# A change to a kernel

A Trainium2 kernel in Tile. Each change is traced through the code before it is run; then its result is given, and at the end why.

## The inputs

From the reference program:

~~~python
kernel_name = 'mk_conv_seq_d4_conv_nchw256_6ddeb5'
~~~

The reference program's inputs, by name, type and shape:

~~~text
x: float32 [16, 256, 28, 28]
L0_conv_weights: float32 [256, 256, 3, 3]
L0_conv_gamma: float32 [256]
L0_conv_beta: float32 [256]
L1_conv_a_move: float32 [256]
L1_conv_a_alpha1: float32 [256]
L1_conv_a_alpha2: float32 [256]
L1_conv_a_w: float32 [256, 256, 3, 3]
L1_conv_a_bn1: float32 [4, 256]
L1_conv_a_bn2: float32 [4, 256]
L1_conv_a_scale: float32 [256]
L1_conv_a_se_w1: float32 [32, 256]
L1_conv_a_se_b1: float32 [32]
L1_conv_a_se_w2: float32 [256, 32]
L1_conv_a_se_b2: float32 [256]
L1_conv_f_move: float32 [256]
L1_conv_f_alpha2: float32 [256]
L1_conv_f_w: float32 [256, 256]
L1_conv_f_bn1: float32 [4, 256]
L1_conv_f_bn2: float32 [4, 256]
L1_conv_f_scale: float32 [256]
L1_conv_f_se_w1: float32 [32, 256]
L1_conv_f_se_b1: float32 [32]
L1_conv_f_se_w2: float32 [256, 32]
L1_conv_f_se_b2: float32 [256]
L2_conv_w1: float32 [256, 256, 3, 3]
L2_conv_w2: float32 [256, 256, 3, 3]
L2_conv_g1: float32 [256]
L2_conv_b1: float32 [256]
L2_conv_g2: float32 [256]
L2_conv_b2: float32 [256]
L2_conv_g3: float32 [256]
L2_conv_b3: float32 [256]
L2_conv_a1: float32 [256]
L2_conv_a2: float32 [256]
L2_conv_a3: float32 [256]
L3_conv_Wq: float32 [64, 256]
L3_conv_Wk: float32 [64, 256]
L3_conv_Wv: float32 [64, 256]
L3_conv_Wp: float32 [256, 64]
~~~

## The kernel

This version passes the check below. Parts that the changes do not touch are left out, as marked.

~~~python
from contextlib import ExitStack
import concourse.bass as bass
import concourse.tile as tile
from concourse import mybir
from concourse.masks import make_identity
from concourse._compat import with_exitstack
F32 = mybir.dt.float32
FR = mybir.dt.float32r
F16 = mybir.dt.float16
BF16 = mybir.dt.bfloat16
I16 = mybir.dt.int16
I32 = mybir.dt.int32
AF = mybir.ActivationFunctionType
ALU = mybir.AluOpType
AX = mybir.AxisListType
ET = mybir.EngineType
PSUM = bass.MemoryType.PSUM
P = 128
B = 16
S = 28
N = S * S
HN = N // 2
HR = S // 2
K9 = 256 * 9
# ... lines 25 to 31 stand in the diff
NC_ = N // MC
EPS = 1e-5
PACK = 4095.0
SAFE = 3.2e6
ROUND = 1.5 * 2**23
LIMIT = 1e18
VECS = (
    ["g0", "b0", "a_move", "a_alpha1", "a_alpha2"]
# ... lines 40 to 42 left out
    + ["f_scale", "g1", "b1", "g2", "b2", "g3", "b3", "a1", "a2", "a3"]
# ... lines 44 to 49 left out
def forward(ctx: ExitStack, tc: tile.TileContext, d: dict, out: bass.AP, careful: bool):
    nc = tc.nc
    V, A, T = nc.vector, nc.scalar, nc.tensor
    const = ctx.enter_context(tc.tile_pool(name="const", bufs=1))
    wpool = ctx.enter_context(tc.tile_pool(name="wpool", bufs=1))
    small = ctx.enter_context(tc.tile_pool(name="small", bufs=3))
    xpool = ctx.enter_context(tc.tile_pool(name="xpool", bufs=1))
    dram = ctx.enter_context(tc.tile_pool(name="dram", bufs=1, space=bass.MemoryType.DRAM))
    vec = const.tile([P, len(VECS), 2], F32, name="vec")
    nc.gpsimd.dma_start(out=vec, in_=d["vecs"])
    def pv(name):
        return vec[:, VECS.index(name), :]
    ones = const.tile([P, 1], F32, name="ones")
# ... lines 63 to 69 stand in the diff
        return t
    CHUNKS = [(k, g) for g in range(3) for k in range(2)]
    rounding, unrounding = (const.tile([P, 1], F32, name=n) for n in ("rounding", "unrounding"))
    for t, c in ((rounding, ROUND), (unrounding, -ROUND)):
        nc.gpsimd.memset(t, c)
    doubts = const.tile([P, 4 * NB + 10], F32, name="doubts")
    nc.gpsimd.memset(doubts, 0.0)
    PIECE = K9 // 3
    nonzero = None if careful else const.tile([P, 18], F32, name="nonzero")
    def vtile(name):
        return const.tile([P, 2], F32, name=name)
    def tt(o, a, b, op):
        V.tensor_tensor(o, a, b, op)
        return o
    def rsqrt(name, v, half=None, beside=None):
        r, t = (const.tile(list(v.shape), F32, name=name + q) for q in ("_r", "_t"))
        A.activation(t, v, AF.Sqrt)
        if beside:
            beside()
        V.reciprocal(r, t)
        tt(t, r, r, ALU.mult)
        if half is not None:
            tt(r, r, half, ALU.mult)
        else:
            V.tensor_scalar(r, r, -0.5, None, ALU.mult)
        tt(t, t, v, ALU.mult)
        V.scalar_tensor_tensor(r, t, -3.0, r, ALU.add, ALU.mult)
        return r
    class Moments:
        def __init__(self, name, early, late, early_count):
            self.parts = const.tile([P, 2, early, 6], F32, tag="parts", name=name + "_parts")
            self.fin = const.tile([P, 2, 3 + 6 * late], F32, name=name + "_fin")
            self.mv = const.tile([P, 2, 2], F32, name=name + "_mv")
            self.early, self.count, self.name = early, float(early_count), name
        def part(self, at, k):
            return self.parts[:, k, at, :] if at < self.early else self.fin[:, k, 6 * (at - self.early) + 3:][:, 0:6]
        def gather(self):
            nc.gpsimd.memset(self.fin[:, :, 0:1], self.count)
            for k in range(2):
                V.bn_aggr(self.fin[:, k, 1:3], self.parts[:, k].rearrange("p c s -> p (c s)"))
            V.tensor_scalar(self.fin[:, :, 2:3], self.fin[:, :, 2:3], self.count, None, ALU.mult)
        def doubt(self, out):
            n = 0
            for p in (self.parts[:, 0].rearrange("p c s -> p (c s)"), self.fin[:, 0, 3:]):
# ... lines 114 to 117 left out
                nc.gpsimd.tensor_tensor(q, q, p[:, :, 0], ALU.mult)
                nc.gpsimd.tensor_tensor(q, q, p[:, :, 2], ALU.add)
                nc.gpsimd.tensor_scalar(q, q, 1.0 / SAFE, None, ALU.mult)
        def __call__(self):
# ... lines 122 to 128 stand in the diff
            tt(e, sf, sf, ALU.mult)
# ... lines 130 to 150 stand in the diff
        if sf is not None:
            tt(e, sf, sf, ALU.mult)
            V.tensor_scalar(e, e, 1e-30, 1.0 / EPS, ALU.max, ALU.mult)
            V.reciprocal(e, e)
            m, var = moments()
            v, mean = tt(v, var, e, ALU.add), lambda: m
        else:
            v, mean = moments()
        A.activation(t, v, AF.Sqrt)
        tt(gm, mean(), gamma, ALU.mult)
# ... lines 161 to 165 left out
        return gamma, tt(c, c, t, ALU.add)
# ... lines 167 to 170 left out
    def packed_weights(pool, **kw):
        return pool.tile([P, 6, 3, P], SIGNS, name="wpk", **kw)
# ... lines 173 to 175 left out
    def load_ahead(steps, n, now=True):
        for s in steps[:n] if now else ():
            s.load()
        return [lambda s=s, t=t: (s.work(), t.load() if t else None)[0] for s, t in zip(steps, steps[n:] + [None] * n)]
# ... lines 180 to 192 left out
    def weight_sums(room, src, total, at):
        parts = const.tile([P, 2, 3], F32, name=f"abs_{at}")
# ... lines 195 to 218 left out
        i, r0, rows = block
# ... lines 220 to 224 left out
    def sign_layer(pads, w, temp, room, sign, post, steps, moments, blocks, together=1):
# ... lines 226 to 229 left out
        def products(*js):
            for j in js:
                pss[j] = conv_ps()
            for n, (k, g) in enumerate(CHUNKS):
                for j, (h, r0, rows) in ((j, p) for j in js for p in pieces(blocks[j])):
                    for t in range(3):
                        r, c = divmod(3 * g + t, 3)
                        r += r0
                        T.matmul(
                            pss[j][:, n // size if careful else h, :rows * S].rearrange("p (a b) -> p a b", b=S),
                            lhsT=w[:, n, t, :], rhs=pads[:, blocks[j][0] % 2, k, r:r + rows, c:c + S],
                            start=(n % size == 0 and t == 0), stop=(n % size == size - 1 and t == 2),
                        )
# ... lines 243 to 258 left out
        late = None
        gathered = False
        with tc.manual_schedule(engines={ET.PE, ET.Activation, ET.DVE, ET.SP}):
            sign_image(0)
            for j, block in enumerate(blocks):
# ... lines 264 to 273 left out
                for p in range(len(pieces(block))):
# ... lines 275 to 277 left out
                    late = step() if step else None
# ... lines 279 to 282 left out
        assert not steps and not late
    def inner(pad, k, r0=0, r1=S):
        return pad[:, k, 1 + r0:1 + r1, 1:S + 1]
    def img(ap):
        return ap.rearrange("p (a b) -> p a b", b=S)
    def combine(name, a, f, c=0.0):
        v = vtile(name)
# ... lines 290 to 293 left out
    sf0, sf1, sf2 = vtile("sf0"), vtile("sf1"), vtile("sf2")
    w0 = packed_weights(wpool, tag="wa")
    n0d = [dram.tile([P, 2, N], I16, name=f"n0d_{b}") for b in range(B)]
    x2d = [dram.tile([P, 2, N], F32, name=f"x2d_{b}") for b in range(B)]
    x2 = [None] * B
    def room_x2(b, pool=xpool, bufs=3):
        x2[b] = pool.tile([P, 2, N], F32, tag="x2", name=f"x2_{b}", bufs=bufs)
    def load_x2(b, *room):
        room_x2(b, *room)
        nc.sync.dma_start(out=x2[b], in_=x2d[b])
    with tc.tile_pool(name="ps_conv", bufs=3, space=PSUM) as psc, \
            tc.tile_pool(name="ps_sm", bufs=2, space=PSUM) as pss:
        def conv_ps():
            return psc.tile([P, 2, 512], F32, tag="cv", name="cv")
        idle = const.tile([P, 512], BF16, name="idle")
        def keep_busy(n):
            ps = pss.tile([P, 512], F32, tag="sm", name="unused")
# ... lines 311 to 317 stand in the diff
                    xs[b] = ph.tile([P, 2, N], F32, tag="xs", name=f"xs{b}", bufs=4)
                for r0, r1 in rows:
                    n = slice(r0 * S, r1 * S)
                    nc.sync.dma_start(out=xs[b][:, :, n], in_=d["x"][b][:, :, n])
                if integers:
                    ns[b] = ph.tile([P, 2, N], I16, tag="n", name=f"n{b}", bufs=2)
                    nc.sync.dma_start(out=ns[b], in_=n0d[b])
            def sign0(b, rows, out):
                for k in range(2):
                    A.activation(out(k), img(xs[b][:, k, :])[:, rows], AF.Sign, saturate=False)
                if rows.stop == S and b + 3 < B:
                    load_x(b + 3)
            def temp(tag):
                return ph.tile([P, HN if careful else N], F32, tag=tag, name=tag, bufs=2)
            def room0(block, part):
                b, r0, rows = block
                if part:
                    return ph.tile([P, 2, HN], F32, tag="rn", name="ab", bufs=2)[:, :, :rows * S]
                if r0 == 0:
                    ns[b] = ph.tile([P, 2, N], I16, tag="n", name=f"n{b}", bufs=2)
                return ns[b][:, :, r0 * S:(r0 + rows) * S]
            signs = sign_weights(ph, w0, d["w0"], ("yu", 6), sg=("t1", 2))
            nc.gpsimd.memset(idle, 0.0)
            keep_busy(10)
            top, bottom = ((0, HR + 1),), ((HR + 1, S),)
# ... lines 343 to 345 left out
            for step in signs[1:]:
                step.load()
            load_x(1, rows=top + bottom)
            load_x(2)
# ... lines 350 to 356 stand in the diff
            fw = [ph.tile([P, 2, 256], FR, name=f"fw_{i}") for i in range(2)]
            def w1_step(k, c):
                sts, parts = [], []
                def load():
                    sts.append(xpool.tile([P, 3, 256], F32, tag="x2", name="st", bufs=3))
                    nc.sync.dma_start(out=sts[0], in_=d["w1"][k, :, c::3, :])
                def sums_of_taps():
# ... lines 364 to 370 left out
                    for u, (w, f) in enumerate(((st[:, 0, :], 1.0), (s, 0.5), (m, 0.5), (st[:, 2, :], -1.0))):
                        parts.append((w, f, *(x[:, k, c, u, :] for x in w1)))
                def high():
                    for w, f, hi, lo in parts:
                        A.activation(hi, w, AF.Copy, scale=f * UP)
                def low():
                    for w, f, hi, lo in parts:
                        V.scalar_tensor_tensor(
                            lo, w, f * UP, hi.bitcast(F32) if careful else hi, ALU.mult, ALU.subtract
                        )
                return Step(load, sums_of_taps), high, low
            def fw_step():
                sts = []
                def load():
                    sts.append(xpool.tile([P, 3, 256], F32, tag="x2", name="stf", bufs=3))
# ... lines 386 to 388 left out
            s_bn, c_bn = (const.tile([P, 4, 2], F32, name=q) for q in ("s_bn", "c_bn"))
            s1, s2, s3, s4 = (s_bn[:, i, :] for i in range(4))
            c1, c2, c3, c4 = (c_bn[:, i, :] for i in range(4))
            cc, zb2 = vtile("cc"), vtile("zb2")
            ra1, ra2, rf2, us1, ns1 = (vtile(q) for q in ("ra1", "ra2", "rf2", "us1", "ns1"))
            mix_x, mix_y, mix_c = (const.tile([P, 2, 2], F32, name=n) for n in ("mix_x", "mix_y", "mix_c"))
# ... lines 395 to 404 stand in the diff
                )
                for i, n in enumerate(("a_alpha2", "f_alpha2")):
                    nc.gpsimd.tensor_copy(doubts[:, 4 * NB + 6 + 2 * i:4 * NB + 8 + 2 * i], pv(n))
                v = const.tile([P, 4, 2], F32, name="v_bn")
                for i, bn in enumerate(bns):
                    V.tensor_scalar(v[:, 2 * i:2 * i + 2], bn[:, 3::4], EPS, None, ALU.add)
                r = rsqrt("bn", v)
                for i, bn in enumerate(bns):
                    two = slice(2 * i, 2 * i + 2)
                    tt(s_bn[:, two], bn[:, 0::4], r[:, two], ALU.mult)
# ... lines 415 to 420 stand in the diff
                V.tensor_scalar(ns1, s1, -1.0 / UP, None, ALU.mult)
                tt(zb2, c2, pv("f_move"), ALU.add)
                for g, (q, scale) in enumerate((("a", pv("a_scale")), ("f", pv("f_scale")))):
                    V.tensor_scalar(mix_x[:, g], scale, 1.0 / N, None, ALU.mult)
                    V.tensor_scalar(mix_y[:, g], scale, -1.0 / N, 1.0 / N, ALU.mult, ALU.add)
                tt(mix_c[:, 1], pv("f_scale"), c2, ALU.mult)
            def gate_weights():
                for g, q in enumerate("af"):
                    rows = slice(32 * g, 32 * g + 32)
# ... lines 430 to 434 left out
            def room_sums():
                return xpool.tile([P, PIECE], F32, tag="x2", name="sts", bufs=3)
            signs2, sums0 = sign_weights(xpool, w2a, d["w2a"], ("x2", 3), tmp=ph), weight_sums(room_sums, d["w0_rows"], sf0, 0)
            w1_steps = [w1_step(k, c) for k in range(2) for c in range(3)]
            ahead = load_ahead([t for s, *three in zip((w for w, _, _ in w1_steps), sums0, signs2) for t in (s, *three)] + [fw_step()], 2)
            steps = [constants]
            for (_, high, low), taps, add_up, sign in zip(w1_steps, ahead[0::3], ahead[1::3], ahead[2::3]):
# ... lines 442 to 446 left out
            def post0(block, ab):
                b, r0, rows = block
                for mo in range(2):
                    for h, _, m in pieces(block):
                        V.bn_stats(mom.part(first_part(block) + h, mo), ab[:, mo, h * HN:h * HN + m * S])
                if r0 + rows == S:
                    nc.gpsimd.dma_start(out=n0d[b], in_=ns[b])
                return ()
            mom = block_moments("l0", PARTS)
# ... lines 456 to 466 left out
                ps = pss.tile([64, 2], F32, tag="sm", name="hid")
# ... lines 468 to 474 left out
            vs = ph.tile([P, 2, 4, 2, HR, S + 2], FR, tag="vs", name="vs")
# ... lines 476 to 501 left out
            def enter(b, k, sc):
                x = xs[b][:, k, :]
                V.scalar_tensor_tensor(
                    x, ns[b][:, k, :], sc[:, k:k + 1], x, ALU.mult, ALU.add,
                    accum_out=sums_of(b + 1)[0][:, 0, k:k + 1],
# ... lines 507 to 519 left out
            def widen(b, u, copy=A.copy):
                if not careful:
                    v, w = (
                        t[:, b % 2, u].rearrange("p k i c -> p (k i c)") for t in (vs, vs16)
# ... lines 524 to 531 left out
            def conv(b, mo, u, ps, parts=range(2)):
                for part in parts:
                    w, v = w1[part], (vs16, vs)[part]
                    for k in range(2):
                        for c in range(3):
                            T.matmul(
                                ps.rearrange("p (a b) -> p a b", b=S),
                                lhsT=w[:, k, c, u, mo * P:(mo + 1) * P],
                                rhs=v[:, b % 2, u, k, :, c:c + S],
                                start=((part, k, c) == (0, 0, 0)),
                                stop=((part, k, c) == (1, 1, 2)),
                            )
            uvs = wpool.tile([P, 2, 2, HN], F32, tag="wa", name="uvs")
            ys, us = {}, {}
            pairs = {}
            def conv_pair(b, mo, i, u, parts=range(2)):
# ... lines 548 to 553 stand in the diff
                    for i, u in enumerate((1, 2)):
                        conv(0, 0, u, ps[:, i, :HN], (part,))
            def sum_pair_a(b, mo):
                t = temp("t1")[:, :HN]
                A.activation(
                    t, pairs[b, mo, True][:, 0, :HN], AF.Identity, bias=c1[:, mo:mo + 1], scale=us1[:, mo:mo + 1]
                )
                pairs[b, mo] = t
            def sum_pair_b(b, mo):
                ps, t = pairs.pop((b, mo, True)), pairs.pop((b, mo))
                uv = uvs[:, mo]
# ... lines 565 to 572 stand in the diff
                for i in rows:
                    V.scalar_tensor_tensor(
                        two[:, i], ps[:, i, :HN].rearrange("p (a b) -> p a b", b=S), us1[:, mo:mo + 1],
                        uv[:, i].rearrange("p (a b) -> p a b", b=S), ALU.mult, ALU.add,
                    )
            def prelu(y, alpha, beta, mo, total):
                if careful:
                    V.scalar_tensor_tensor(
                        y, relu_neg(y), beta[:, mo:mo + 1], y, ALU.mult, ALU.add, accum_out=total
                    )
                else:
                    V.scalar_tensor_tensor(y, y, pv(alpha)[:, mo:mo + 1], y, ALU.mult, ALU.max, accum_out=total)
            def prelu_y(b, mo):
                prelu(ys[b, mo], "a_alpha2", ra2, mo, sums_of(b + 1)[1][:, 0, mo:mo + 1])
            BOTH, ONE, TWO = slice(0, 2), slice(0, 1), slice(1, 2)
            def hidden_x(t, some=BOTH):
                p = small.tile([P, 2, 2], F32, tag="g0", name="g0")
                tt(p[:, some], sums_of(t)[0][:, some], mix_x[:, some], ALU.mult)
                return p
            def hidden_a(t, p, some=BOTH):
                r = small.tile([P, 2, 2], F32, tag="g1", name="g1")
# ... lines 594 to 596 left out
            def hidden_b(t, sums, some=BOTH):
                h = hidden[t % 3]
                for g, ps in list(enumerate(sums))[some]:
                    rows = slice(32 * g, 32 * g + 32)
                    A.activation(h[rows, g:g + 1], ps, AF.Relu, bias=b_1[rows])
                return h
            def gates(h, f=None, some=BOTH):
                ps = pss.tile([P, 2, 2], F32, tag="sm", name="gate")
                g = small.tile([P, 2, 2], F32, tag="gate", name="gates")
                for k in range(2):
                    T.matmul(ps[:, k, some], lhsT=w_2[:, k * P:(k + 1) * P], rhs=h[:, some], start=True, stop=True)
                A.activation(g.rearrange("p i k -> p k i")[:, :, some], ps[:, :, some], AF.Sigmoid)
                if f is not None:
                    return tt(f, g[:, 1], s_bn[:, 3], ALU.mult)
                tt(g[:, some], g[:, some], s_bn[:, 1::2][:, some], ALU.mult)
                return g
# ... lines 613 to 615 left out
            def branch1_b(b, k):
# ... lines 617 to 619 left out
                V.scalar_tensor_tensor(
                    x2[b][:, k, :], xs[b][:, k, :], bi0[:, k:k + 1], ys.pop((b, k)), ALU.add, ALU.mult,
                    accum_out=sums_of(b + 2)[0][:, 1, k:k + 1],
# ... lines 623 to 639 left out
            def unit_u(b, mo, u=None):
                m, ps = slice(mo, mo + 1), us[b, mo][:, :, :HN]
                if u is None:
                    u = full("yu", f"u{b}_{mo}", 6)
                A.activation(halves(u), ps, AF.Identity, bias=c3[:, m], scale=s3[:, m])
                us[b, mo] = u
            def unit_b(b, mo):
                prelu(us[b, mo], "f_alpha2", rf2, mo, sums_of(b + 2)[1][:, 1, mo:mo + 1])
# ... lines 648 to 658 left out
            def products(x, bias, y, out, op=ALU.add):
                V.scalar_tensor_tensor(full("rn", "product", 2), x, bias, y, op, ALU.mult, accum_out=out)
            def squares2(b, k):
                squares(x2[b][:, k, :], shift[:, k:k + 1], sum_sq[:, k, b:b + 1])
            sum_x2, sum_sq = (const.tile([P, 2, B], F32, name=q) for q in ("sum_x2", "sum_sq"))
            shift = vtile("shift")
            def iteration(b):
# ... lines 666 to 738 left out
                for late in lates:
                    late()
                if one:
                    conv1x1(b - 1)
            def last_iteration(b):
                conv_pair(b, 0, 0, 1)
                conv_pair(b, 0, 1, 2)
                for k in range(2):
                    unit_u(b - 2, k)
                prelu_y(b - 1, 1)
                for k in range(2):
                    unit_b(b - 2, k)
                sum_pair_a(b, 0)
                h = hidden_b(b, hidden_a(b, hidden_x(b)))
                conv_pair(b, 0, 0, 0)
                sum_pair_b(b, 0)
                g = gates(h)
                for k in range(2):
                    branch1_a(b - 1, k, g[:, 0])
                conv_pair(b, 0, 1, 3)
# ... lines 759 to 762 left out
                conv_pair(b, 1, 0, 1)
# ... lines 764 to 768 left out
                prelu_y(b, 0)
                conv_pair(b, 1, 1, 2)
                for k in range(2):
                    unit_u(b - 1, k)
# ... lines 773 to 786 stand in the diff
                rows_out(b, 1, (1,))
                prelu_y(b, 1)
                keep_busy(10)
                h = hidden_a(B, px, ONE)
                branch2(b - 1, 1, g[:, 1])
                return h
            sc0 = bi0 = zb1 = nbi0 = None
# ... lines 794 to 804 stand in the diff
                widen(0, 1)
                widen(0, 2, V.tensor_copy)
                nbi0 = combine("nbi0", bi0, -1.0)
                tt(mix_c[:, 0], pv("a_scale"), bi0, ALU.mult)
# ... lines 809 to 819 left out
                g = gates(hidden_b(B, h, ONE), some=ONE)
                keep_busy(14)
# ... lines 822 to 826 left out
                conv1x1(b)
                sv, su = (q[:, 1] for q in sums_of(B + 1))
                sum_vv, sum_uv, m1, v1, d1 = (vtile(q) for q in ("svv", "suv", "l1_m", "l1_v", "l1_d"))
                of_g, without_g = (const.tile([P, 2, 2], F32, name=n) for n in ("of_g", "without_g"))
# ... lines 831 to 865 stand in the diff
                    tt(t, of_g, g.unsqueeze(1).to_broadcast([P, 2, 2]), ALU.mult)
                    tt(dqg[:, 0:2], t, without_g, ALU.add)
                    tt(w, dqg[:, 0:2], dqg[:, 0::2], ALU.mult)
                    tt(v1, w[:, 1], v1, ALU.add)
                    tt(v1, v1, w[:, 0], ALU.subtract)
                    return v1, lambda: tt(m1, dqg[:, 0], shift, ALU.subtract)
                sg1, bg1 = sign_norm("l2a", moments1, pv("g1"), pv("b1"))
                for k in range(2):
                    branch2(b, k, g)
        ppool = ctx.enter_context(tc.tile_pool(name="ppool", bufs=1))
        pt = [ppool.tile([P, 2, N], F32, name=f"p_{b}") for b in range(B)]
# ... lines 877 to 883 stand in the diff
                return ph.tile([P, 2, HN], F32, tag="ab", name="ab", bufs=3)[:, :, :block[2] * S]
            keep_busy(6)
            order = [B - 3, B - 2, B - 1] + list(range(B - 3))
            def sign2(x, scale, bias, rows, out):
                for k in range(2):
                    A.activation(
                        out(k), img(x[:, k, :])[:, rows], AF.Sign,
                        bias=bias[:, k:k + 1], scale=scale[:, k:k + 1], saturate=False,
                    )
            def load_p(i):
                b = order[i]
                x2[b] = pt[b]
                nc.sync.dma_start(out=x2[b], in_=x2d[b])
            def sign2a(i, rows, out):
                sign2(x2[order[i]], sg1, bg1, rows, out)
                if rows.stop == S and i + 5 < B:
# ... lines 900 to 902 left out
            def post2(order, alpha, mom, doubt):
                if careful:
                    beta = combine(mom.name + "_beta", alpha, -1.0, 1.0)
                def post(block, ab):
                    i, r0, rows = block
                    for mo in range(2):
                        y = ab[:, mo]
                        p = pt[order[i]][:, mo, r0 * S:(r0 + rows) * S]
                        if careful:
                            r = temp("t1")[:, :rows * S]
                            A.activation(r, y, AF.Relu, scale=-1.0)
                            V.scalar_tensor_tensor(p, r, beta[:, mo:mo + 1], y, ALU.mult, ALU.add)
                        else:
                            V.scalar_tensor_tensor(p, y, alpha[:, mo:mo + 1], y, ALU.mult, ALU.max)
                        for h, _, m in pieces(block):
                            V.bn_stats(mom.part(first_part(block) + h, mo), p[:, h * HN:h * HN + m * S])
                    def square(h, m):
                        A.activation(
                            temp("t2")[:, :m * S], ab[:, 0, h * HN:h * HN + m * S], AF.Square, scale=SAFE**-0.5,
                            accum_out=doubt[:, first_part(block) + h:first_part(block) + h + 1],
                        )
                    squares = [lambda h=h, m=m: square(h, m) for h, _, m in pieces(block) if not careful]
# ... lines 925 to 930 left out
            def late_squares():
                with tc.manual_schedule(engines={ET.Activation}):
# ... lines 933 to 935 left out
            if careful:
                steps = sign_weights(xpool, w2b, d["w2b"], ("x2", 3), tmp=ph)
# ... lines 938 to 941 left out
            mom = block_moments("l2b", HALVES)
            sign_layer(fpads, w2a, temp, room2, sign2a, post2(order, pv("a1"), mom, doubts[:, 2 * NB:3 * NB]), steps, mom, HALVES)
            late_squares()
            keep_busy(30)
            sg2, bg2 = sign_norm("l2b", mom, pv("g2"), pv("b2"), sf1)
            mom = block_moments("l2c", HALVES)
            sign_layer(
                fpads, w2b, temp, room2, lambda i, rows, out: sign2(pt[i], sg2, bg2, rows, out),
# ... lines 950 to 959 stand in the diff
    nc.sync.dma_start(out=wqk, in_=d["wqk"])
    nc.sync.dma_start(out=wv, in_=d["wv"])
    for i in range(2):
        nc.sync.dma_start(out=wp[64 * i:64 * i + 64, :], in_=d["wp"])
    if careful:
        finish_to(tc, sg3, bg3, pv("a3"), pt, load_x2, x2, xd := [
            dram.tile([P, 2, N], F32, name=f"xd_{b}") for b in range(B)
        ])
        va = [const.tile([MC, NC_, P], F32, tag=f"pad{i}", name=f"va{i}") for i in range(2)]
# ... lines 969 to 972 left out
    worst = const.tile([P, 4 * B], F32, name="worst")
    nc.gpsimd.memset(worst, 0.0)
    flag = const.tile([P, 1], I32, name="flag")
    finish = (sg3, bg3, pt, x2d, x2, load_x2, idle)
    keys = [wpool.tile([P, NC_, 4, 32], F32, tag=t, name=f"keys{t}") for t in ("wa", "wa2")]
    attend_unshifted(tc, d, out, wqk, wv, wp, keys, worst, (doubts, nonzero), flag, pv, finish)
    return nc.values_load(flag[0:1, 0:1], min_val=0, max_val=P)
@with_exitstack
def finish_to(ctx, tc, sg3, bg3, alpha, x, load_x2, x2, xd):
    nc = tc.nc
    V, A = nc.vector, nc.scalar
    ph = ctx.enter_context(tc.tile_pool(name="ph3", bufs=2))
    beta = ph.tile([P, 2], F32, name="na3")
    V.tensor_scalar(beta, alpha, -1.0, 1.0, ALU.mult, ALU.add)
    for b in range(B):
        load_x2(b)
        for k in range(2):
            v, r = x[b][:, k, :], ph.tile([P, N], F32, tag="r", name="r")
            A.activation(v, v, AF.Identity, bias=bg3[:, k:k + 1], scale=sg3[:, k:k + 1])
            V.tensor_tensor(v, v, x2[b][:, k, :], ALU.add)
# ... lines 993 to 995 left out
def two_banks(pool, tag):
    return pool.tile([P, 2, 512], F32, tag=tag, name=tag)
# ... lines 998 to 1000 left out
    ps = two_banks(pool, "mi")
# ... lines 1002 to 1009 left out
def attend_unshifted(ctx, tc, d, out, wqk, wv, wp, keys, worst, doubts, flag, pv, finish):
    nc = tc.nc
    V, A, T = nc.vector, nc.scalar, nc.tensor
    sg3, bg3, x, x2d, x2, load_x2, idle = finish
    ph = ctx.enter_context(tc.tile_pool(name="ph3", bufs=1))
    pssc = ctx.enter_context(tc.tile_pool(name="ps_sc", bufs=2, space=PSUM))
    psav = ctx.enter_context(tc.tile_pool(name="ps_av", bufs=1, space=PSUM))
    psmi = ctx.enter_context(tc.tile_pool(name="ps_mi", bufs=1, space=PSUM))
    pssm = ctx.enter_context(tc.tile_pool(name="ps_sm", bufs=1, space=PSUM))
# ... lines 1019 to 1025 left out
    alpha = pv("a3")
    def buf(name, bufs, dt=F32, shape=(P, 2, HN)):
        return ph.tile(list(shape), dt, tag=name, name=name, bufs=bufs)
    def one_bank(pool, tag):
        return pool.tile([P, 512], F32, tag=tag, name=tag)
    def finish_a(b, n=slice(0, N), ks=range(2)):
        for k in ks:
            v = x[b][:, k, n]
            A.activation(v, v, AF.Identity, bias=bg3[:, k:k + 1], scale=sg3[:, k:k + 1])
        if b >= 2 and 1 in ks:
            nc.gpsimd.dma_start(out=x[b], in_=x2d[b], accum_op=ALU.add)
    def finish_b(b, n=slice(0, N), ks=range(2)):
        for k in ks:
            v = x[b][:, k, n]
            if b < 2:
                V.tensor_tensor(v, v, x2[b][:, k, n], ALU.add)
            V.scalar_tensor_tensor(v, v, alpha[:, k:k + 1], v, ALU.mult, ALU.max)
    def keep_busy(n):
        ps = one_bank(pssm, "sm")
        for _ in range(n):
            T.matmul(ps, lhsT=idle[:, 0:P], rhs=idle, start=True, stop=True)
# ... lines 1047 to 1063 left out
    def scores(b, c):
        ps = two_banks(pssc, "sc")
        chunk = keys[b % 2].rearrange("p c g i -> p c (g i)")[:, c, :]
        for h in range(2):
            rows = slice(64 * h, 64 * h + 64)
# ... lines 1069 to 1072 left out
        A.activation(e, ps[:, :, :HN], AF.Exp, scale=0.125)
    def sum_up(b, *cs):
        for c in cs:
            late, e = c > 3, es[b, c]
            if c in (1, 5):
                sums[b, late] = buf(f"sum{c}", 2)
                (V if late else nc.gpsimd).tensor_tensor(sums[b, late], es[b, c - 1], e, ALU.add)
            elif c in (2, 3, 6):
                (V if late else nc.gpsimd).tensor_tensor(sums[b, late], sums[b, late], e, ALU.add)
# ... lines 1082 to 1087 left out
    def values(b, c):
        if c == 0:
            avs[b] = one_bank(psav, "av")
        side_by_side(avs[b], va[b % 2][:, c, :], es[b, c], c == 0, c == NC_ - 1)
    os, dns = [None] * B, [None] * B
    def take_values(b, n=slice(0, HN)):
        if n.start == 0:
# ... lines 1095 to 1101 stand in the diff
    def invert(b, n=slice(0, HN)):
        V.reciprocal(os[b][1][:, n], dns[b][:, n])
    def normalize(b, n=slice(0, HN)):
        o, r = os[b]
        V.tensor_tensor(o[:, n], o[:, n], r[:, n], ALU.mult)
    def watch(b, n=slice(0, HN)):
        for j, t in enumerate((dns[b], os[b][1])):
            i = 4 * b + 2 * (n.start > 0) + j
            A.activation(buf("junk", 1, shape=(P, HN))[:, n], t[:, n], AF.Copy, accum_out=worst[:, i:i + 1])
    def project_v(b):
        ps = one_bank(pssm, "sm")
# ... lines 1113 to 1125 left out
    def project(b, mo, ps=None, n=slice(0, HN), pool=psmi):
        ps = two_banks(pool, "mi" if pool is psmi else "sc") if ps is None else ps
        apart = isinstance(ps, list)
        size = n.stop - n.start
        for h in range(2):
            rows = slice(64 * h, 64 * h + 64)
            T.matmul(
                (ps[h] if apart else ps[:, h])[:, :size], lhsT=wp[rows, mo * P:(mo + 1) * P], rhs=os[b][0][rows, n],
                start=True, stop=True,
            )
        v = halves(x[b][:, mo, :])[:, :, n]
        def add():
            if apart:
                for h in range(2):
                    V.tensor_tensor(v[:, h], ps[h][:, :size], v[:, h], ALU.add)
            else:
                V.tensor_tensor(v, ps[:, :, :size], v, ALU.add)
        return add
    w1, ok, sure, some = (ph.tile([P, 1], F32, name=n) for n in ("w1", "ok", "sure", "some"))
    def doubts_so_far():
        V.tensor_reduce(sure, doubts[0], AX.X, ALU.max)
        V.tensor_scalar(sure, sure, 1.0, None, ALU.is_le)
        V.tensor_reduce(some, doubts[1], AX.X, ALU.min)
        V.scalar_tensor_tensor(sure, some, K9 / 3.0, sure, ALU.is_ge, ALU.mult)
    def raise_flag(ps):
        V.tensor_reduce(w1, worst, AX.X, ALU.add)
        V.scalar_tensor_tensor(ok, w1, LIMIT, sure, ALU.is_le, ALU.mult)
        T.matmul(ps[0:1, 0:1], lhsT=ok, rhs=turned[:, 0, 0:1], start=True, stop=True)
        return lambda: V.tensor_scalar(flag[0:1, :], ps[0:1, 0:1], -1.0, float(P), ALU.mult, ALU.add)
    def store(b, mo=slice(0, 2), queue=nc.sync):
        queue.dma_start(out=out[b][:, mo], in_=x[b][:, mo])
    for b in range(2):
# ... lines 1158 to 1168 stand in the diff
            queries(0, h, ps[h])
            keys_to(0, 0, h, ps[h])
        finish_a(1)
        scores(0, 0)
        project_v(0)
        finish_b(1, ks=(0,))
        turn_v(0)
        finish_b(1, ks=(1,))
        V.transpose(ones.rearrange("p a i -> p (a i)"), turned.rearrange("p a i -> p (a i)"))
        for b in range(B - 1):
# ... lines 1179 to 1181 left out
            if b == 0:
                finish_a(2)
            if b > 1:
                project(b - 2, 0)()
# ... lines 1186 to 1191 left out
            ps = two_banks(psmi, "mi")
# ... lines 1193 to 1219 left out
            if b > 1:
                project(b - 2, 1)()
# ... lines 1222 to 1229 left out
        project(b - 2, 0)()
# ... lines 1231 to 1241 left out
        project(b - 2, 1)()
        store(b - 2)
        doubts_so_far()
        for mo in range(2):
            project(b - 1, mo, pool=pssc)()
        store(b - 1)
# ... lines 1248 to 1253 stand in the diff
        parts = [slice(0, HN // 2), slice(HN // 2, HN)]
        os[b] = (buf("o", 2, shape=(P, HN)), buf("r", 2, shape=(P, HN)))
# ... lines 1256 to 1282 stand in the diff
@with_exitstack
def attend_shifted(ctx, tc, d, out, wqk, wv, wp, va, xd):
    nc = tc.nc
    V, A, T = nc.vector, nc.scalar, nc.tensor
    ph = ctx.enter_context(tc.tile_pool(name="ph4", bufs=1))
    pssc = ctx.enter_context(tc.tile_pool(name="ps_sc", bufs=2, space=PSUM))
    psav = ctx.enter_context(tc.tile_pool(name="ps_av", bufs=1, space=PSUM))
    psmi = ctx.enter_context(tc.tile_pool(name="ps_mi", bufs=1, space=PSUM))
    ident = ph.tile([P, P], F32, name="ident")
    make_identity(nc, ident)
    qk = [ph.tile([65, 2, N], F32, name=f"qk{i}") for i in range(2)]
# ... lines 1294 to 1296 left out
    x2 = [None] * B
    def load(b):
        x2[b] = ph.tile([P, 2, N], F32, tag="x", name=f"x_{b}", bufs=4)
        nc.sync.dma_start(out=x2[b], in_=xd[b])
    def qkv(b):
        q, k_, v_ = qa[b % 2], ka[b % 2], va[b % 2]
        ps = two_banks(psmi, "mi")
        for k in range(2):
            for h in range(2):
                T.matmul(
                    ps[:, h, :HN], lhsT=wqk[:, k, :], rhs=x2[b][:, k, h * HN:(h + 1) * HN],
# ... lines 1308 to 1311 left out
        project_v(nc, psmi, v_, x2[b], wv)
# ... lines 1313 to 1326 left out
        ps = two_banks(psav, "av")
# ... lines 1328 to 1360 left out
    def project(b, o):
        for mo in range(2):
            ps = two_banks(psmi, "mi")
            for h in range(2):
                T.matmul(
                    ps[:, h, :HN], lhsT=wp[0:64, mo * P:(mo + 1) * P], rhs=o[:, h, :], start=True, stop=True
                )
            x = halves(x2[b][:, mo, :])
            V.tensor_tensor(x, ps[:, :, :HN], x, ALU.add)
        nc.sync.dma_start(out=out[b], in_=x2[b])
# ... lines 1371 to 1437 left out
~~~

## The check

Each version is built for the chip and then run in the instruction-level simulator with its race detector on. The run must end, and the outputs must be finite and agree with the reference within bounds. A version can fail by a data race, a semaphore race, a deadlock, NaN or inf, wrong values, a read of memory that it has not written, or a refusal by the build. The simulator fills memory that was never written with NaN and refuses most reads of bytes that still belong to an earlier tile. Tile gives a tile its slot at its first write; tiles of one tag take their slots in the order in which the code first writes them, while other ready work may be reordered; a deadlock over slots is found when the kernel is built.

## Change 1, to the kernel above

~~~diff
--- before.py
+++ after.py
@@ -25,7 +25,7 @@
 HALVES = [(j // 2, HR * (j % 2), HR) for j in range(2 * B)]
 PARTS = HALVES[:-1] + [(B - 1, r, HR // 2) for r in (HR, HR + HR // 2)]
 NB = len(PARTS)
-IMAGES = [(i, 0, S) for i in range(B - 1)]
+IMAGES = [(i, 0, S) for i in range(B - 2)]
 EARLY = 22
 MC = 112
 GN, GC = N // 4, MC // 4
@@ -63,7 +63,7 @@
     nc.gpsimd.memset(ones, 1.0)
     SIGNS = FR if careful else F16
     def sign_pads(pool, tag):
-        t = pool.tile([P, 2, 2, S + 2, S + 2], SIGNS, tag=tag, name="fpads")
+        t = pool.tile([P, 2, 2, S + 2, S + 2], SIGNS, name="fpads", **({"tag": tag} if tag else {}))
         for i in (0, S + 1):
             for edge in (t[:, :, :, i:i + 1, :], t[:, :, :, :, i:i + 1]):
                 nc.gpsimd.memset(edge.bitcast(F32) if careful else edge, 0.0)
@@ -122,7 +122,7 @@
             for k in range(2):
                 V.bn_aggr(self.mv[:, k, :], self.fin[:, k, :])
             return self.mv[:, :, 0], self.mv[:, :, 1]
-    def norm(name, moments, gamma, beta, sf=None, then=lambda r: None, shifts=()):
+    def norm(name, moments, gamma, beta, sf=None, then=lambda r: None, late=False):
         half, e = vtile(name + "_half"), vtile(name + "_e")
         V.tensor_scalar(half, gamma, -0.5, None, ALU.mult)
         if sf is not None:
@@ -130,21 +130,24 @@
             V.tensor_scalar(e, e, 1e-30, 1.0 / EPS, ALU.max, ALU.mult)
             V.reciprocal(e, e)
         m, var = moments()
-        v, c, less = vtile(name + "_v"), vtile(name + "_c"), vtile(name + "_less") if shifts else None
+        v, c, less = vtile(name + "_v"), vtile(name + "_c"), vtile(name + "_less") if late else None
         if sf is not None:
             tt(v, var, e, ALU.add)
         else:
             V.tensor_scalar(v, var, EPS, None, ALU.add)
-        r = rsqrt(name, v, half, (lambda: V.tensor_scalar(less, m, -1.0, None, ALU.mult)) if shifts else None)
+        r = rsqrt(name, v, half, (lambda: V.tensor_scalar(less, m, -1.0, None, ALU.mult)) if late else None)
         then(r)
-        if not shifts:
+        if not late:
             tt(c, m, r, ALU.mult)
             return r, tt(c, beta, c, ALU.subtract)
-        cs = [vtile(f"{name}_c{i}") for i in range(len(shifts))]
-        for o, b in zip(cs, shifts):
+        def shift(b):
+            o = vtile(f"{name}_shift{len(made)}")
+            made.append(o)
             for k in range(2):
                 A.activation(o[:, k:k + 1], r[:, k:k + 1], AF.Identity, bias=b[:, k:k + 1], scale=less[:, k:k + 1])
-        return r, *cs
+            return o
+        made = []
+        return r, shift
     def sign_norm(name, moments, gamma, beta, sf=None):
         hb, e, v, t, c, gm, hv = (vtile(f"{name}_{q}") for q in ("hb", "e", "v", "t", "c", "gm", "hv"))
         V.tensor_scalar(hb, beta, 0.5, None, ALU.mult)
@@ -311,7 +314,7 @@
             for _ in range(n):
                 tc.keep_in_program_order(T.matmul(ps, lhsT=idle[:, 0:P], rhs=idle, start=True, stop=True))
         with tc.tile_pool(name="ph1", bufs=1) as ph:
-            fpads = sign_pads(ph, "vs")
+            fpads = sign_pads(ph, "vs") if careful else sign_pads(const, None)
             xs, ns = [None] * B, [None] * B
             def load_x(b, integers=False, rows=((0, S),)):
                 if not xs[b]:
@@ -350,7 +353,10 @@
             A.activation(small.tile([P, 1], F32, tag="mv", name="root"), ones, AF.Sqrt)
             for step in signs:
                 step.work()()
-            pads = [const.tile([P, 2, S + 2, S + 2], BF16, tag=f"pad{i}", name=f"pad{i}") for i in range(2)]
+            pads = [
+                const.tile([P, 2, S + 2, S + 2], BF16, tag=f"pad{i}", name=f"pad{i}") if careful
+                else fpads[:, i].bitcast(BF16) for i in range(2)
+            ]
             HI = FR if careful else F16
             UP = 1.0 if careful else 2.0**15
             w1 = [ph.tile([P, 2, 3, 4, 256], dt, name=f"w1_{i}") for i, dt in enumerate((HI, FR))]
@@ -395,10 +401,10 @@
             w_1, w_2, b_1 = (ph.tile(sh, F32, name=n) for sh, n in (([P, 2, 64], "se1"), ([P, 256], "se2"), ([64, 1], "seb")))
             for t in (w_1, w_2):
                 nc.gpsimd.memset(t, 0.0)
-            moved = vtile("moved")
+            moved, b3c = vtile("moved"), vtile("b3c")
             def constants():
                 tt(moved, pv("b0"), pv("a_move"), ALU.add)
-                for p in pads:
+                for p in pads if careful else ():
                     nc.gpsimd.memset(p, 0.0)
                 nc.gpsimd.tensor_copy(
                     doubts[:, 4 * NB:4 * NB + 6], vec[:, VECS.index("a1"):VECS.index("a3") + 1, :].rearrange("p i k -> p (i k)")
@@ -415,6 +421,7 @@
                     tt(c_bn[:, two], bn[:, 2::4], s_bn[:, two], ALU.mult)
                     tt(c_bn[:, two], bn[:, 1::4], c_bn[:, two], ALU.subtract)
                 tt(cc, c2, c4, ALU.add)
+                tt(b3c, pv("b3"), cc, ALU.add)
                 for o, q in ((ra1, "a_alpha1"), (ra2, "a_alpha2"), (rf2, "f_alpha2")):
                     V.tensor_scalar(o, pv(q), -1.0, 1.0, ALU.mult, ALU.add)
                 V.tensor_scalar(us1, s1, 1.0 / UP, None, ALU.mult)
@@ -548,6 +555,10 @@
                 if i == 0 and 0 in parts:
                     pairs[b, mo, u > 0 and u < 3] = conv_ps()
                 conv(b, mo, u, pairs[b, mo, u > 0 and u < 3][:, i, :HN], parts)
+            def conv_alone(b, mo, i, u, parts=range(2)):
+                if 0 in parts:
+                    alone[i] = conv_ps()
+                conv(b, mo, u, alone[i][:, i, :HN], parts)
             def first_pair():
                 ps = pairs[0, 0, True] = conv_ps()
                 for part in range(2):
@@ -565,8 +576,9 @@
                 for i, s in enumerate((us1, ns1)):
                     V.scalar_tensor_tensor(uv[:, i], ps[:, 1, :HN], s[:, mo:mo + 1], t, ALU.mult, ALU.add)
                 pairs[b, mo] = uv
+            alone = {}
             def rows_out(b, mo, rows=range(2)):
-                ps, uv = pairs[b, mo, False], pairs[b, mo]
+                ps, uv = alone[rows[0]] if alone else pairs[b, mo, False], pairs[b, mo]
                 if 0 in rows:
                     ys[b, mo] = full("yu", f"y{b}_{mo}", 6)
                 two = ys[b, mo].rearrange("p (a two b) -> p two a b", two=2, b=S)
@@ -773,14 +785,14 @@
                     unit_b(b - 1, k)
                 squares2(b - 2, 1)
                 px = hidden_x(B, TWO)
-                conv_pair(b, 1, 0, 0, (0,))
+                conv_alone(b, 1, 0, 0, (0,))
                 h = hidden_a(B, px, TWO)
                 sum_pair_b(b, 1)
                 h = hidden_b(B, h, TWO)
-                conv_pair(b, 1, 0, 0, (1,))
+                conv_alone(b, 1, 0, 0, (1,))
                 rows_out(b, 1, (0,))
                 g = gates(h, some=TWO)
-                conv_pair(b, 1, 1, 3)
+                conv_alone(b, 1, 1, 3)
                 branch2(b - 1, 0, g[:, 1])
                 squares2(b - 1, 0)
                 px = hidden_x(B, ONE)
@@ -794,11 +806,13 @@
             def first(sc):
                 enter(0, 0, sc)
             with tc.manual_schedule(engines={ET.PE, ET.DVE, ET.Activation}):
-                sc0, zb1, bi0 = norm("l0", mom, pv("g0"), pv("b0"), sf0, first, (moved, pv("b0")))
+                sc0, shift0 = norm("l0", mom, pv("g0"), pv("b0"), sf0, first, True)
+                zb1 = shift0(moved)
                 mom.doubt(doubts[:, 0:2 * NB])
                 sign1(0, 0)
                 enter(0, 1, sc0)
                 sign1(0, 1)
+                bi0 = shift0(pv("b0"))
                 for k in range(2):
                     for u in (1, 2):
                         transform(0, u, k)
@@ -831,35 +845,35 @@
                 sum_uu = of_g[:, 1]
                 dqg = const.tile([P, 3, 2], F32, name="dqg")
                 squares(x2[b][:, 0, :], shift[:, 0:1], sum_vv[:, 0:1])
-                for i, v in ((b, sum_vv[:, 1:2]), (b - 1, sum_sq[:, 1, b - 1:b])):
-                    products(x2[i][:, 1, :], shift[:, 1:2], x2[i][:, 1, :], v)
+                products(x2[b][:, 1, :], shift[:, 1:2], x2[b][:, 1, :], sum_vv[:, 1:2])
                 last = wpool.tile([P, 2, N], F32, tag="wa", name="last")
+                V.tensor_reduce(m1, sum_x2[:, :, 0:B - 1], AX.X, ALU.add)
+                tt(d1, sv, sum_x2[:, :, b - 1], ALU.add)
+                tt(m1, m1, sv, ALU.add)
+                V.scalar_tensor_tensor(d1, shift, 2.0 * N, d1, ALU.mult, ALU.add)
                 px = hidden_x(B + 1, TWO)
-                V.tensor_reduce(m1, sum_x2[:, :, 0:B - 1], AX.X, ALU.add)
-                tt(m1, m1, sv, ALU.add)
                 V.scalar_tensor_tensor(without_g[:, 0], m1, 1.0 / (B * N), shift, ALU.mult, ALU.add)
-                unit_u(b, 0, last[:, 0, :])
-                unit_b(b, 0)
-                tt(d1, sv, sum_x2[:, :, b - 1], ALU.add)
-                V.scalar_tensor_tensor(d1, shift, 2.0 * N, d1, ALU.mult, ALU.add)
                 V.scalar_tensor_tensor(
                     sum_vv[:, 1:2], d1[:, 1:2], shift[:, 1:2], sum_vv[:, 1:2], ALU.mult, ALU.add
                 )
+                products(x2[b - 1][:, 1, :], shift[:, 1:2], x2[b - 1][:, 1, :], sum_sq[:, 1, b - 1:b])
+                unit_u(b, 0, last[:, 0, :])
+                unit_b(b, 0)
+                V.tensor_reduce(v1, sum_sq[:, :, 0:B - 1], AX.X, ALU.add)
                 unit_u(b, 1, last[:, 1, :])
                 unit_b(b, 1)
                 keep_busy(14)
                 for k in range(2):
                     squares(us[b, k], 0.0, sum_uu[:, k:k + 1], (B * N)**-0.5)
                 h = hidden_b(B + 1, hidden_a(B + 1, px, TWO), TWO)
-                for k in range(2):
-                    products(x2[b][:, k, :], shift[:, k:k + 1], us[b, k], sum_uv[:, k:k + 1])
+                tt(v1, v1, sum_vv, ALU.add)
                 V.tensor_scalar(of_g[:, 0], su, 1.0 / (B * N), None, ALU.mult)
+                products(x2[b][:, 0, :], shift[:, 0:1], us[b, 0], sum_uv[:, 0:1])
+                V.tensor_scalar(v1, v1, 1.0 / (B * N), EPS, ALU.mult, ALU.add)
+                products(x2[b][:, 1, :], shift[:, 1:2], us[b, 1], sum_uv[:, 1:2])
+                g = gates(h, dqg[:, 2], TWO)
                 V.tensor_scalar(without_g[:, 1], sum_uv, 2.0 / (B * N), None, ALU.mult)
-                V.tensor_reduce(v1, sum_sq[:, :, 0:B - 1], AX.X, ALU.add)
-                tt(v1, v1, sum_vv, ALU.add)
-                V.tensor_scalar(v1, v1, 1.0 / (B * N), EPS, ALU.mult, ALU.add)
-                g = gates(h, dqg[:, 2], TWO)
-                keep_busy(14)
+                keep_busy(9)
                 A.activation(small.tile([P, 1], F32, tag="mv", name="root"), ones, AF.Sqrt)
                 def moments1():
                     t, w = (const.tile([P, 2, 2], F32, name=n) for n in ("l1_t", "l1_w"))
@@ -877,7 +891,8 @@
         with tc.tile_pool(name="ph2", bufs=1) as ph:
             if careful:
                 w2b = packed_weights(ph, tag="wb")
-            fpads = sign_pads(ph, "fpads")
+            if careful:
+                fpads = sign_pads(ph, "fpads")
             def temp(tag):
                 return ph.tile([P, HN], F32, tag=tag, name=tag, bufs=2)
             def room2(block, part):
@@ -950,10 +965,15 @@
                 post2(range(B), pv("a2"), mom, doubts[:, 3 * NB:4 * NB]), [], mom, HALVES,
             )
             late_squares()
-            keep_busy(45)
-            sg3, bg3 = norm("l2c", mom, pv("g3"), pv("b3"), sf2)
-            tt(bg3, bg3, cc, ALU.add)
-            A.activation(small.tile([P, 2], F32, tag="mv", name="e"), sg3, AF.Exp, scale=0.0)
+            if careful:
+                keep_busy(45)
+                sg3, bg3 = norm("l2c", mom, pv("g3"), pv("b3"), sf2)
+                tt(bg3, bg3, cc, ALU.add)
+            else:
+                keep_busy(39)
+                with tc.manual_schedule(engines={ET.DVE, ET.Activation}):
+                    sg3, shift3 = norm("l2c", mom, pv("g3"), pv("b3"), sf2, late=True)
+                    bg3 = shift3(b3c)
     wqk = const.tile([P, 2, P], F32, name="wqk")
     wv = const.tile([P, 2, 64], F32, name="wv")
     wp = const.tile([P, 256], F32, name="wp")
@@ -1095,7 +1115,7 @@
             os[b] = (buf("o", 2, shape=(P, HN)), buf("r", 2, shape=(P, HN)))
         A.copy(os[b][0][:, n], avs[b][:, n])
     def denominators(b):
-        dns[b] = two_banks(pssc, "sc")[:, 0, :HN] if b == B - 1 else one_bank(pssm, "sm")
+        dns[b] = last[:, 0, :HN] if b == B - 1 else one_bank(pssm, "sm")
         parts = [sums[b, False], sums[b, True], es[b, NC_ - 1]] if b >= B - 2 else [sums[b, True]]
         for i, e in enumerate(parts):
             side_by_side(dns[b], ones.rearrange("p a i -> p (a i)"), e, i == 0, i == len(parts) - 1)
@@ -1158,11 +1178,19 @@
         load_x2(b)
     with tc.manual_schedule(engines={ET.PE, ET.Activation, ET.DVE, ET.Pool}):
         ps = [two_banks(psmi, "mi"), two_banks(pssc, "sc")]
-        for h in range(2):
-            n = slice(h * HN, h * HN + HN)
-            finish_a(0, n)
-            finish_b(0, n)
+        cuts = [slice(h * HN, h * HN + HN) for h in range(2)]
+        for n in cuts:
+            v = x[0][:, 1, n]
+            V.scalar_tensor_tensor(v, v, sg3[:, 1:2], x2[0][:, 1, n], ALU.mult, ALU.add)
+        for h, n in enumerate(cuts):
+            finish_a(0, n, (0,))
+            v, w = (x[0][:, k, n] for k in range(2))
+            A.activation(w, w, AF.Identity, bias=bg3[:, 1:2])
+            V.tensor_tensor(v, v, x2[0][:, 0, n], ALU.add)
+            for k, y in enumerate((v, w)):
+                V.scalar_tensor_tensor(y, y, alpha[:, k:k + 1], y, ALU.mult, ALU.max)
             queries_keys(0, h, ps[h])
+        A.activation(ph.tile([P, 2], F32, name="e"), sg3, AF.Exp, scale=0.0)
         keep_busy(8)
         for h in range(2):
             keys_to(0, 1, h, ps[h])
@@ -1248,6 +1276,7 @@
         watch(b - 1)
         for c in range(3):
             values(b, c)
+        last = two_banks(pssc, "sc")
         denominators(b)
         for c in range(3, NC_):
             values(b, c)
@@ -1256,27 +1285,27 @@
         r = os[b][1]
         watched = [worst[:, i:i + 1] for i in range(4 * b, 4 * b + 4)]
         junk = buf("junk", 1, shape=(P, HN))
-        A.activation(junk, dns[b], AF.Copy, accum_out=watched[0])
         for n in parts:
             invert(b, n)
-        A.activation(junk[:, parts[0]], r[:, parts[0]], AF.Copy, accum_out=watched[1])
         V.tensor_reduce(watched[2], r[:, parts[1]], AX.X, ALU.add)
         A.copy(os[b][0], avs[b][:, :HN])
-        up = raise_flag(two_banks(psmi, "mi")[:, 0, :])
+        A.activation(junk, dns[b], AF.Copy, accum_out=watched[0])
+        A.activation(junk[:, parts[0]], r[:, parts[0]], AF.Copy, accum_out=watched[1])
         for n in parts:
             normalize(b, n)
-        up()
         adds = [
             project(b, mo, ps, n) for n, mo, ps in (
                 (parts[0], 0, two_banks(psmi, "mi")),
                 (parts[0], 1, two_banks(pssc, "sc")),
                 (parts[1], 0, [one_bank(pssm, "sm"), one_bank(psav, "av")]),
-                (parts[1], 1, two_banks(pssc, "sc")),
             )
         ]
-        for add in adds[0::2]:
-            add()
+        adds[0]()
+        up = raise_flag(last[:, 1, :])
+        adds.append(project(b, 1, two_banks(psmi, "mi"), parts[1]))
+        adds[2]()
         store(b, slice(0, 1), nc.scalar)
+        up()
         for add in adds[1::2]:
             add()
         store(b, slice(1, 2), nc.scalar)
~~~

### Trace

1. Hunks in order.
- `IMAGES` shrinks from 15 to 14 entries.
- `sign_pads` makes its tag optional.
- `norm` trades `shifts` for `late` and returns a closure.
- The fast `fpads` moves to `const`, and `pads` becomes two BF16 views of it. The zeroing of `pads` is kept for `careful` only.
- `b3c` is new.
- `conv_alone` with `alone` gives each half of the last pair its own PSUM tile, and `rows_out` selects between them.
- The layer-0 norm takes its shifts lazily.
- The layer-1 moment arithmetic is reordered.
- ph2 no longer makes a fast `fpads`.
- The l2c norm splits into two branches.
- In attention, `dns[B-1]` comes from `last`, image 0 is finished in another order, the Exp warm-up moves, and the tail's flag and projections are rearranged.

2. `IMAGES`. Does anything lose image 14? `PARTS` holds halves of every image except the final half, which it splits in two, so 33 entries. The consumer of `IMAGES` lies in left-out lines 195 to 218. The printed block code accepts halves of image 14: `room0` allocates `ns[b]` only when `r0 == 0` and returns a row slice, `post0` stores on `r0 + rows == S`, and `bn_stats` indexes by `first_part(block) + h`. The pieces of image 14 stay two, so the step count tested by `assert not steps and not late` should be the same. How the tail is joined to `IMAGES` is unseen, which leaves a residual risk and no finding.

3. `fpads` as `pads`. Shape [P,2,2,30,30] F16 gives `fpads[:, i]` as [P,2,30,30], and a BF16 bitcast keeps that shape. Who writes the borders? `sign_pads` zeroes rows 0 and 29 and columns 0 and 29 for both indices, and zero bits are zero in both types. `sign0` and `sign1` appear to work through `inner`, which covers 1 to 28; `sign1`'s body is left out. The interior holds finite signs from layer 0 in any case, so NaN cannot enter there. Phase 2 writes F16 signs into the interior again, and the borders are not written in any printed line in between. `const` gains 2·2·900·2 = 7200 bytes and loses two pads of 3600, so the net is zero; ph2 loses 7200. The ph1 tag `vs` is sized by the larger `vs` tile, so it does not grow.

4. The last read of a layer-0 sign against the first layer-1 sign: image 15 reads index 1, image 14 index 0, and `sign1(0, ...)` now overwrites the index 0 bytes. Both are accesses to one tile, so Tile adds the WAR wait. No slot wait is involved, because the buffer is a permanent `const` tile.

5. `norm(late)`. The call `norm("l0", mom, pv("g0"), pv("b0"), sf0, first, True)` binds `then=first, late=True`. `less` is written through `beside` inside `rsqrt`, before any `shift` call. `made` is assigned before `norm` returns, so the closure finds it. The value is r·(−m)+b, as before. `zb1 = shift0(moved)` precedes `sign1(0, 0)`. `bi0` is first used in printed lines by `combine("nbi0", bi0, -1.0)` and `mix_c`, after its definition. `sign1`'s body is left out; the sign wants b0 + a_move − m·r, which is exactly `zb1`.

6. `alone`. `ps, uv = alone[rows[0]] if alone else pairs[b, mo, False], pairs[b, mo]` parses as a pair whose first element is the conditional. Earlier calls find `alone` empty. The mo = 0 call of the last iteration comes before the printed `prelu_y(b, 0)`, hence before `conv_alone`. For mo = 1, `rows=(0,)` takes `alone[0]`, written at `[:, 0, :HN]`, and `(1,)` takes `alone[1]`, written at `[:, 1, :HN]`; `ps[:, i, :HN]` reads those same halves. The untouched halves are never read. `part` 0 starts and `part` 1 stops in the same tile, because `if 0 in parts` allocates only once.

7. Do the three `cv` slots suffice there? The mo = 1 `True` pair holds one, `alone[0]` a second, `alone[1]` the third. The mo = 0 `False` pair was consumed before `prelu_y(b, 0)`, and `unit_u(b - 1, k)` reads its PSUM before `conv_alone`. `sum_pair_b(b, 1)` sits between, needing only the `True` pair. No cycle forms.

8. Layer-1 moments with b = 15. `v1` reduces `sum_sq[:, :, 0:15]`; entry [1, 14] is written by `products(x2[b - 1][:, 1, :], ...)` above it, and [0, 14] by `squares2(b - 1, 0)`. `d1` is complete (sv plus `sum_x2[..., 14]`, plus 2N·shift) before it is multiplied into `sum_vv[:, 1:2]`. `tt(v1, v1, sum_vv, ALU.add)` follows that update. `sum_uv` is read only after both `products` on `us`. `gates` writes `dqg[:, 2]` before `moments1` uses it. The arithmetic is unchanged.

9. `bg3`. `b3c` is b3 + cc, written after `cc` in `constants`, so `shift3(b3c)` yields b3 + cc − m·r, equal to the former two steps. The branch on `careful` defines `sg3` and `bg3` on both sides.

10. Image 0. For k = 1: x·sg3 + x2 on DVE, then Identity with bias bg3, then the max form. For k = 0: `finish_a(0, n, (0,))` skips its DMA as b < 2, then adds x2, then the max. Both match the old result, and `queries_keys` still comes after. Does the tile named "e" in `ph` clash with the exponent tiles? Their allocation is in left-out lines 1069 to 1072, so it stays open and unproved.

11. Tail PSUM. `last` takes one `sc` slot: bank 0 for `dns`, bank 1 for the flag. The (parts[0], 1) projection takes the other. `psmi` has one slot: its first tile is read by `adds[0]()`, which is issued before the second `two_banks(psmi, "mi")`, so the slot frees. `psav` is freed by `A.copy(os[b][0], ...)`, issued earlier.

12. Flag. Both `watched` accumulations and the `V.tensor_reduce` into `watched[2]` precede `raise_flag`; `watched[3]` keeps its memset zero. The matmul writes `last[0:1, 1, 0:1]`, a different bank from `dns`, so its start flag does not disturb bank 0 (the Trainium skill's PSUM page limits clearing to one bank). `up()` reads that word after the matmul, by Tile's RAW wait. `adds[2]` is (parts[1], 0), so the first store has both halves of mo 0; `adds[1::2]` covers both halves of mo 1.

13. Weighing: no printed line shows a fault. The riskiest new access is the second `mi` tile in a one-slot pool, closed by `adds[0]()` ahead of it. Residual doubt sits in the unseen uses of `IMAGES` and of the name "e". The forecast is a pass.

Verdict before the run: it passes the check (chance of passing: 82 in 100).

### Result

The version passed the check. It also gave the right result on a Trainium2 chip.

## Why change 1 passed

A near version deadlocked:

~~~text
DeadlockException: Deadlock detected!
Tile sc_8792 (needed by I-8799, InstMatmult from kernel.py::1152) is waiting for a slot of tag 'sc' (without tag= or offset=, a tile's tag is its name) of pool 'ps_sc' (bufs=2); all of that tag's slots are held by sc_8762, sc_8789.
If the tiles on a line above must be live at the same time, raise bufs= for their tag or give some of them another tag.
  line 1462, in kernel: with tile.TileContext(nc) as tc:
~~~

From that version to this one:

~~~diff
--- before.py
+++ after.py
@@ -1299,9 +1299,9 @@
                 (parts[0], 1, two_banks(pssc, "sc")),
                 (parts[1], 0, [one_bank(pssm, "sm"), one_bank(psav, "av")]),
-                (parts[1], 1, two_banks(pssc, "sc")),
             )
         ]
         adds[0]()
         up = raise_flag(last[:, 1, :])
+        adds.append(project(b, 1, two_banks(psmi, "mi"), parts[1]))
         adds[2]()
         store(b, slice(0, 1), nc.scalar)
~~~

The tightest place is slots of tag `sc` in the tail; the message gives that pool `bufs=2`. `last = two_banks(pssc, "sc")` takes one slot and must live until `up()` has read the flag from `last[:, 1, :]`. `(parts[0], 1, two_banks(pssc, "sc"))` takes the other and is freed only by the `add()` in `adds[1::2]`, after `up()`.

The near version asked for a third, `(parts[1], 1, two_banks(pssc, "sc"))`, inside the `adds` list. That matmul was written before `raise_flag(last[:, 1, :])`, the later use of `last`, and before any add. The message shows the outcome: one `sc` tile needed by an `InstMatmult`, both slots held. It gives the holders as `sc_8762` and `sc_8789`; they are likely `last` and the (parts[0], 1) tile.

Here the fourth projection is `adds.append(project(b, 1, two_banks(psmi, "mi"), parts[1]))`. It takes the `mi` slot, and `adds[0]()`, the only reader of the earlier `mi` tile, stands before it, so the slot can be released. The rule, a slot frees only after its holder's last use, comes from the message and the code's order.

The trace in hindsight. The forecast was right. Steps 11 and 13 decided it: they count the two `sc` holders and name the second `mi` tile, closed by `adds[0]()`; the near version's deadlock is what this avoids.

Step 12 is false in "Both `watched` accumulations and the `V.tensor_reduce` into `watched[2]` precede `raise_flag`; `watched[3]` keeps its memset zero" only if other code wrote `watched[3]`; no printed line does, so it stands. 

Step 2 rested on the left-out use of `IMAGES`, step 5 on `sign1`'s body, step 10 left the name "e" open; the pass settles those doubts for this build. Step 3's zero net in `const` recounts: 7200 gained, two of 3600 lost.

To carry over. When a change under `manual_schedule` keeps a PSUM tile of a two-slot tag alive for a later use, count every tile of that tag first written before that last use, and check that a freeing read is written before any request that finds both slots held.
